# A change to a kernel

A Trainium2 kernel in raw Bass. Each change is traced through the code before it is run; then its result is given, and at the end why.

## The inputs

From the reference program:

~~~python
kernel_name = 'mk_decoder_postln_d2_seqx_r8_8f6f4b'
~~~

The reference program's inputs, by name, type and shape:

~~~text
x: float32 [4, 256, 128]
ctx_512: float32 [4, 256, 64]
L0_attn_W_qkv: float32 [384, 128]
L0_attn_W_out: float32 [128, 128]
L0_xattn_ln1_g: float32 [128]
L0_xattn_ln1_b: float32 [128]
L0_xattn_ln2_g: float32 [128]
L0_xattn_ln2_b: float32 [128]
L0_xattn_a1_wq: float32 [16, 128, 32]
L0_xattn_a1_wk: float32 [16, 128, 32]
L0_xattn_a1_wv: float32 [16, 128, 32]
L0_xattn_a1_li1_w: float32 [512, 128]
L0_xattn_a1_li1_b: float32 [128]
L0_xattn_a1_lnx_g: float32 [128]
L0_xattn_a1_lnx_b: float32 [128]
L0_xattn_a1_lny_g: float32 [128]
L0_xattn_a1_lny_b: float32 [128]
L0_xattn_a1_ln3_g: float32 [128]
L0_xattn_a1_ln3_b: float32 [128]
L0_xattn_a1_li2_w: float32 [128, 512]
L0_xattn_a1_li2_b: float32 [512]
L0_xattn_a1_li3_w: float32 [512, 128]
L0_xattn_a1_li3_b: float32 [128]
L0_xattn_a2_wq: float32 [16, 128, 32]
L0_xattn_a2_wk: float32 [16, 64, 32]
L0_xattn_a2_wv: float32 [16, 64, 32]
L0_xattn_a2_li1_w: float32 [512, 128]
L0_xattn_a2_li1_b: float32 [128]
L0_xattn_a2_lnx_g: float32 [128]
L0_xattn_a2_lnx_b: float32 [128]
L0_xattn_a2_lny_g: float32 [64]
L0_xattn_a2_lny_b: float32 [64]
L0_xattn_a2_ln3_g: float32 [128]
L0_xattn_a2_ln3_b: float32 [128]
L0_xattn_a2_li2_w: float32 [128, 512]
L0_xattn_a2_li2_b: float32 [512]
L0_xattn_a2_li3_w: float32 [512, 128]
L0_xattn_a2_li3_b: float32 [128]
L0_ffn_router_w: float32 [128, 16]
L0_ffn_router_b: float32 [16]
L0_ffn_w1: float32 [16, 128, 256]
L0_ffn_b1: float32 [16, 256]
L0_ffn_w2: float32 [16, 256, 128]
L0_ffn_b2: float32 [16, 128]
L1_attn_W_K: float32 [16, 64, 128]
L1_attn_W_Q: float32 [16, 64, 128]
L1_attn_W_V: float32 [16, 64, 128]
L1_attn_W_O: float32 [128, 1024]
L1_xattn_Wq: float32 [128, 128]
L1_xattn_bq: float32 [128]
L1_xattn_Wk: float32 [64, 128]
L1_xattn_bk: float32 [128]
L1_xattn_Wv: float32 [64, 128]
L1_xattn_bv: float32 [128]
L1_xattn_Wo: float32 [128, 128]
L1_xattn_bo: float32 [128]
L1_ffn_Wr: float32 [128, 8]
L1_ffn_W1: float32 [8, 128, 512]
L1_ffn_b1: float32 [8, 512]
L1_ffn_W2: float32 [8, 512, 128]
L1_ffn_b2: float32 [8, 128]
~~~

## The kernel

This version passes the check below. Parts that the changes do not touch are left out, as marked.

~~~python
import concourse.bass as bass
from concourse import mybir
from contextlib import ExitStack
import numpy as np
fp32 = mybir.dt.float32
bf16 = mybir.dt.bfloat16
f32r = mybir.dt.float32r
u32 = mybir.dt.uint32
ALU = mybir.AluOpType
ACT = mybir.ActivationFunctionType
AX = mybir.AxisListType
P = 128
NB, T, C, CC = 4, 256, 128, 64
TT = T // P
HEADS = 16
EPS = 1e-5
BUCKET = 64
HD0 = C // HEADS
# ... lines 19 to 38 left out
for _n, _w in [("ident", P), ("same_head", P), ("head_of", HEADS), ("later_key", 3 * P), ("earlier", P),
# ... lines 40 to 42 left out
def shape_constants():
    p, f = np.arange(P)[:, None], np.arange(P)[None, :]
    later = (p > f)
    parts = {
        "ident": p == f, "same_head": p // HD0 == f // HD0,
        "head_of": p // HD0 == np.arange(HEADS)[None, :],
# ... lines 49 to 63 left out
    "ctx": {"ctx_wk": (2 * CC, 512), "ctx_wv": (2 * CC, 512)},
    "a2": {"a2_wq": (C, 512), "a2_li1": (P, 512), "a2_li2": (C, 512), "a2_li3": (P, 512)},
    "m0": {"router": (C, E0), "ffn0_b2": (E0, C)},
    "l1": {"l1_wq": (C, 1024), "l1_wk": (C, 1024), "l1_wv": (C, 1024), "l1_wo": (P, 1024)},
    "lx": {"lx_wq": (C, C), "lx_wo": (P, 512)},
    "m1": {"router1": (C, E1), "ffn1_b2": (P, 4 * C)},
}
L1_IN_A1 = {"l1_wq": 0, "l1_wk": 1024, "l1_wv": 2048}
PARTS = 4
EXPERT_PARTS = {"ffn0_w1": E0 * I0 // PARTS, "ffn0_w2": 2 * E0 * C // PARTS,
                "ffn1_w1": E1 * I1 // PARTS, "ffn1_w2": 4 * E1 * C // PARTS}
ATTENTIONS = [
    dict(name="a1", d=32, scale=32 ** -0.5, kind="keep_later", wq="a1_wq", wk="a1_wk", wv="a1_wv", wo="a1_li1", group="a1"),
    dict(name="a2", d=32, scale=32 ** -0.5, kind="full", wq="a2_wq", wk="ctx_wk", wv="ctx_wv", wo="a2_li1", group="a2"),
    dict(name="l1", d=64, scale=1 / 8, kind="causal", wq="l1_wq", wk="l1_wk", wv="l1_wv", wo="l1_wo", group="l1"),
    dict(name="lx", d=32, scale=8 ** -0.5, kind="full", wq="lx_wq", wk="ctx_wk", wv="ctx_wv", wo="lx_wo", group="lx"),
]
A1, A2, L1, LX = range(4)
EXP_AND_LN = "natural_log_exp_and_others"
SHIFT_LAG = 9
TURN_AT, SUMS_AT, INVERT_AT, VALUES_AT, REFINE_AT, DIVIDE_AT = 6, 15, 16, 17, 17, 18
STACK_HEADS = 2 * NB * HEADS
OUT_AFTER = HEADS - UNIT + DIVIDE_AT + 1
UNIT_SLOTS = 6
FIRST = -14
UP_LAG = 2
M0_AT = STACK_HEADS + SHIFT_LAG
L1_AT = M0_AT + NB * E0 + UP_LAG
PAIRS = HEADS // 2
LAG = 3
# ... lines 94 to 99 stand in the diff
def context_step(b):
    return 20 if b < 2 else 9
def enter_at(b):
    return (FIRST + 8, HEADS - 10, 2 * HEADS - 9, 3 * HEADS - 10)[b]
def project_at(s):
    return HEADS * s - 8 if s else FIRST + 9
def values_step(s):
    return 17 if s == 0 else 14
def after_at(s):
    return HEADS * s + OUT_AFTER
def route_at(b):
    return after_at(NB + b) + 19 if b < 2 else after_at(2 * NB - 1) + 20
def settle_at(b):
    return M0_AT + E0 * (b + 1) + UP_LAG
def causal_in_at(b):
    return settle_at(b) + 5 if b < 2 else L1_AT + PAIRS * (b - 1) + 1
def causal_out_at(b):
    return L1_AT + PAIRS * b + 13
def cross_in_at(b):
    return L1_AT + PAIRS * b + 18 if b < 2 else LX_AT + HEADS * (b - 2) + 12
def cross_values_at(b):
    return LX_AT + HEADS * b + 4
def mix_at(b):
    return LX_AT + HEADS * b + OUT_AFTER
def head_of(slot):
    if 0 <= slot < STACK_HEADS:
        return slot
    if 0 <= slot - LX_AT < NB * HEADS:
        return STACK_HEADS + slot - LX_AT
    return None
# ... lines 130 to 132 left out
def stream_of(n):
    return n // HEADS if n < STACK_HEADS else LX * NB + (n - STACK_HEADS) // HEADS
def first_unit(s):
    return (s if s < 2 * NB else s - LX * NB + 2 * NB) * HEADS // UNIT
# ... lines 137 to 155 left out
    for slot in range(FIRST, LAST + 1):
# ... lines 157 to 159 left out
        back(slot)
def decoder(nc, A, out):
    ctx = ExitStack()
    with ctx:
        def sb(name, shape, dt=fp32):
            return ctx.enter_context(nc.sbuf_tensor(name, shape, dt))
        def sem(name):
            return ctx.enter_context(nc.semaphore(name))
        def per_batch(name, shape, n=NB, dt=fp32):
            return [sb(f"{name}{b}", shape, dt) for b in range(n)]
        W = {}
        for group, members in WEIGHTS.items():
            for n, (p, w) in members.items():
                if n not in L1_IN_A1 and group != "a1":
                    W[n] = sb("w_" + n, [p, w])
        a1_weights = sb("a1_weights", [P, 3072])
        for k, n in enumerate(WEIGHTS["a1"]):
            W[n] = a1_weights[:, 512 * k:512 * k + 512]
        for n, at in L1_IN_A1.items():
            W[n] = a1_weights[:, at:at + 1024]
        rows, cols, consts = sb("rows", [P, NROWS]), sb("cols", [P, NCOLS]), sb("consts", [P, NCONSTS])
        def row(n):
            return rows[:, ROWS[n][0]:ROWS[n][0] + ROWS[n][1]]
        def col(n, k=0, p=P):
            return cols[0:p, COLS[n][0] + k:COLS[n][0] + k + 1]
        def const(n):
            return consts[:, CONSTS[n][0]:CONSTS[n][0] + CONSTS[n][1]]
        ident = const("ident")
        pair_of16, later_pair16, first_of16, second_of16 = (sb(n, [P, P], bf16) for n in ("pair_of16", "later_pair16",
                                                                                         "first_of16", "second_of16"))
        X, R, Z, U = (per_batch(n, [P, TT, C]) for n in ("X", "R", "Z", "U"))
# ... lines 191 to 196 stand in the diff
        index8 = per_batch("index8_", [P, TT, 8], NB, u32)
        VB = [sb(f"VB{k}", [P, 2048]) for k in range(2)]
        OB = sb("OB", [P, 8, T])
        HE = sb("HE", [P, 2048])
        shift_cols = sb("shift_cols", [P, 4, TT, UNIT])
        shift_rows = sb("shift_rows", [P, 4, T], f32r)
        choice = shift_rows[3 * HD:3 * HD + UNIT, :, :]
        unit_sums, unit_inverse = sb("unit_sums", [P, 2, T]), sb("unit_inverse", [P, 2, T])
        negmax, sums, inverse = (sb(n, [P, 4, 4]) for n in ("negmax", "sums", "inverse"))
        arena_at = nc.sbuf_base() if callable(nc.sbuf_base) else nc.sbuf_base
        arena_at = -(-arena_at // 64) * 64
        sb("arena", [P, 20480 + 16])
        def arena(name, word, shape, dt=fp32):
            return nc.alloc_sbuf_tensor_at(name, shape, dt, offset=arena_at + 4 * word)
        place = [2048 * k for k in range(UNIT_SLOTS)]
        EXP_AT, PART_AT = 12288, 16384
        SQ = [arena(f"stacked_q{k}", place[k], [3 * HD + UNIT, UNIT, T], f32r) for k in range(UNIT_SLOTS)]
        SK = [arena(f"stacked_k{k}", place[k] + 1024, [3 * HD + UNIT, UNIT, T], f32r) for k in range(UNIT_SLOTS)]
        exps = arena("exps", EXP_AT, [P, EXPS, TT, T])
        halves = {n: arena(n, PART_AT + 1024 * k, [P, UNIT, T]) for k, n in enumerate(("q_hi", "q_lo", "k_hi", "k_lo"))}
        mask_parts = OB[:, 0:2, :].rearrange("p a b -> p (a b)")
        experts0 = [[arena(f"ffn0_w{k + 1}_{g}", place[2 + g] + 1024 * k, [P, 1024]) for k in range(2)] for g in range(PARTS)]
        hidden0 = [arena(f"hidden0_{k}", place[0] + 512 * k, [P, 2, T]) for k in range(4)]
        QC = [arena(f"causal_q{k}", (EXP_AT, PART_AT)[k], [P, PAIRS, T]) for k in range(2)]
        KC = [arena(f"causal_k{k}", (EXP_AT, PART_AT)[k] + 2048, [P, PAIRS, T]) for k in range(2)]
        PB = arena("causal_probs", place[0], [P, RING, 4, T])
        PT = arena("causal_turned", place[2], [P, TURNED, 2, 2 * T])
        LQ = [arena(f"packed_q{k}", place[4 + k], [P, UNIT, T], f32r) for k in range(2)]
        LK = [arena(f"packed_k{k}", place[4 + k] + 1024, [P, UNIT, T], f32r) for k in range(2)]
        compact = {"q_hi": YN[0], "q_lo": YN[1], "k_hi": U[0].rearrange("p t c -> p (t c)"),
                   "k_lo": U[1].rearrange("p t c -> p (t c)")}
# ... lines 228 to 242 left out
        def values(s, t, lo, hi):
            w = HEADS * ATTENTIONS[s // NB]["d"]
            return VB[s % 2][:, t * w + lo:t * w + hi]
        def cross_value(s, t, h):
            at = t * C + h * HD0
            return VB[s % 2][:, at:at + HD]
        work = [HE, arena("linear1", EXP_AT, [P, 2048]), HE, HE]
        QS, QN, K0B = ([carve(work[b], 256 * k, TT, C) for b in range(NB)] for k in range(3))
        V0B, CM = [carve(work[b], 768, TT, C + 1) for b in range(NB)], [carve(work[b], 1040, 3, C + HEADS) for b in range(NB)]
        QT, OT = ([carve(work[b], at, T) for b in range(NB)] for at in (1500, 1760))
        HB = [carve(HE, 1024 * k, 4, T) for k in range(2)]
        HX = [carve(HE, 512 * k, 8, SLOT) for k in range(4)]
        shifted0, expd0, combine0 = ([carve(small[b], at, TT, E0) for b in range(NB)] for at in (0, 32, 64))
        onehot0 = [carve(small[b], 96, TT, K0, E0) for b in range(NB)]
        combT = [Z[b][0:E0, :, :].rearrange("p t c -> p (t c)") for b in range(NB)]
        shifted1, expd1, chosen1 = ([carve(small[b], at, TT, E1) for b in range(NB)] for at in (0, 16, 32))
        onehot1 = [carve(small[b], 48, TT, 2, E1) for b in range(NB)]
        top8 = [carve(small[b], 224, TT, 8) for b in range(NB)]
        one, two = ([small[b][:, at:at + TT] for b in range(NB)] for at in (240, 242))
        SC = [ctx.enter_context(nc.psum_tensor(f"SC{k}", [P, 2, TT, T], fp32)) for k in range(2)]
        G = [ctx.enter_context(nc.psum_tensor(f"G{k}", [P, 512], fp32)) for k in range(2)]
        SM = ctx.enter_context(nc.psum_tensor("SM", [P, 512], fp32))
        SO = ctx.enter_context(nc.psum_tensor("SO", [P, 512], fp32))
        sc = [SC[k // 2][:, k % 2, :, :].rearrange("p t q -> p (t q)") for k in range(4)]
        RINGS = {"g": [g[:, :] for g in G], "unit": [SM[:, :]], "out": [SO[:, 0:T]], "up": sc[0:2],
                 "down": sc[2:4], "pair": [SO[:, :]]}
        bank_filled = {r: [sem(f"{r}_filled{k}") for k in range(len(banks))] for r, banks in RINGS.items()}
        bank_emptied = {r: [sem(f"{r}_emptied{k}") for k in range(len(banks))] for r, banks in RINGS.items()}
        weights_in = {group: sem("in_" + group) for group in WEIGHTS}
        consts_in, mask_parts_in, masks_made, tables_in = (sem(n) for n in ("consts_in", "mask_parts_in", "masks_made",
                                                                            "tables_in"))
        def per_batch_sem(name):
            return [sem(f"{name}{b}") for b in range(NB)]
# ... lines 276 to 282 stand in the diff
            per_batch_sem(n) for n in ("variance_ready", "rstd_ready", "z_ready", "u_ready", "bias_ready"))
        logits_shifted, logits_exp, chosen_ready, dispatch_ready, final_ready = (
            per_batch_sem(n) for n in ("logits_shifted", "logits_exp", "chosen_ready", "dispatch_ready", "final_ready"))
        keys_turned = per_batch_sem("keys_turned")
        hi_ready, compact_hi, compact_lo = (sem(n) for n in ("hi_ready", "compact_hi", "compact_lo"))
        packed_in, key_ones_in, packed_cleared = [sem(f"packed_in{u}") for u in range(4)], sem("key_ones_in"), sem("packed_cleared")
        stacked = [sem(f"stacked{k}") for k in range(UNIT_SLOTS)]
        choice_in = sem("choice_in")
        shifts_in = [sem(f"shifts_in{k}") for k in range(4)]
        experts_in = [[sem(f"experts{f}_in{g}") for g in range(PARTS)] for f in range(2)]
        shift_scores, head_max, head_scores, head_exp = (sem(n) for n in ("shift_scores", "head_max", "head_scores",
                                                                          "head_exp"))
        kept_ready, first_inverse, inverse_checked, sums_inverse = (
            sem(n) for n in ("kept_ready", "first_inverse", "inverse_checked", "sums_inverse"))
        scores_ready, max_ready, exp_ready, inverse_ready, probs_ready = (
            sem(n) for n in ("scores_ready", "max_ready", "exp_ready", "inverse_ready", "probs_ready"))
        hidden_ready = sem("hidden_ready")
        tile_number, tiles_of = {}, {r: 0 for r in RINGS}
        def bank_of(key):
            ring, n = tile_number[key]
            return ring, n % len(RINGS[ring]), n // len(RINGS[ring])
        def fill(pe, ring, key):
            tile_number[key] = (ring, tiles_of[ring])
            tiles_of[ring] += 1
            _, k, turn = bank_of(key)
            if turn >= 1:
                pe.wait_ge(bank_emptied[ring][k], turn)
            return RINGS[ring][k]
        def filled(key):
            ring, k, _ = bank_of(key)
            return bank_filled[ring][k], 1
        def wait_filled(eng, key):
            ring, k, turn = bank_of(key)
            eng.wait_ge(bank_filled[ring][k], turn + 1)
            return RINGS[ring][k]
        def emptied(key):
            ring, k, _ = bank_of(key)
            return bank_emptied[ring][k], 1
        def wait_emptied(eng, key):
            ring, k, turn = bank_of(key)
            eng.wait_ge(bank_emptied[ring][k], turn + 1)
# ... lines 324 to 328 left out
        with nc.Block() as block:
            @block.tensor
            def _(pe):
                mm = nc.tensor.matmul
                def transposed(key, src, width=C):
                    g = fill(pe, "g", key)
                    for t in range(TT):
                        last = nc.tensor.transpose(g[0:width, t * P:(t + 1) * P], src[:, t, :], ident)
                    last.then_inc(*filled(key))
# ... lines 338 to 340 left out
                def linear(b):
                    wait_weights(pe, "l0")
                    pe.wait_ge(turned_in[b], 16)
                    for t in range(TT):
                        g = fill(pe, "g", ("qkv", b, t))
                        mm(g[:, 0:3 * C], XN[b][:, t * P:(t + 1) * P], W["qkv"][:, :], start=True, stop=True)\
                            .then_inc(*filled(("qkv", b, t)))
# ... lines 348 to 350 left out
                    pe.wait_ge(ones_made, 2)
                    g = fill(pe, "g", ("ctx", b))
                    w, half = C + 1, slice(0, BUCKET)
                    mm(g[:, 0:w], K0B[b][half, 0, :], V0B[b][half, 0, :], start=True, stop=True)
                    mm(g[:, w:2 * w], K0B[b][:, 0, :], V0B[b][:, 0, :], start=True, stop=True)
                    mm(g[:, 2 * w:3 * w], K0B[b][:, 0, :], V0B[b][:, 0, :], start=True, stop=False)
                    mm(g[:, 2 * w:3 * w], K0B[b][half, 1, :], V0B[b][half, 1, :], start=False, stop=True)\
                        .then_inc(*filled(("ctx", b)))
# ... lines 359 to 365 left out
                    g = fill(pe, "g", ("num", b))
                    w = C + HEADS
                    for n in (1, 2, 3):
                        r, t = BUCKET * (n % 2), n // 2
                        last = mm(g[r:r + BUCKET, t * w:(t + 1) * w], QT[b][:, n * BUCKET:(n + 1) * BUCKET],
                                  CM[b][:, n - 1, :], start=True, stop=True)
                    last.then_inc(*filled(("num", b)))
# ... lines 373 to 378 left out
                    g = fill(pe, "g", ("wout", b))
                    for t in range(TT):
                        last = mm(g[:, t * C:(t + 1) * C], OT[b][:, t * P:(t + 1) * P], W["wout"][:, :], start=True, stop=True)
                    last.then_inc(*filled(("wout", b)))
# ... lines 383 to 389 left out
                def drawn(key, w, src, kr, m):
                    g = fill(pe, "g", key)
                    for k in range(2):
                        c = 2 * m + k
                        last = mm(g[:, k * T:(k + 1) * T], w[kr, c * P:(c + 1) * P], src[kr, :], start=True, stop=True)
                    last.then_inc(*filled(key))
                def drawn_values(key, src, w, kr, t, h=0):
                    g = fill(pe, "g", key)
                    mm(g[:, :], src[kr, t * P:(t + 1) * P], w[kr, h * 512:(h + 1) * 512], start=True, stop=True)\
                        .then_inc(*filled(key))
# ... lines 400 to 423 left out
                def project_out(s, t):
# ... lines 425 to 434 left out
                    g = fill(pe, "g", ("x", s, t))
                    for c in range(chunks):
                        last = mm(g[:, 0:C], OB[:, c0 + c, t * P:(t + 1) * P], W[at["wo"]][:, c * C:(c + 1) * C],
                                  start=c == 0, stop=c == chunks - 1)
                    last.then_inc(*filled(("x", s, t)))
                def after(s):
# ... lines 441 to 451 left out
                    for t in range(TT):
# ... lines 453 to 455 left out
                        g = fill(pe, "g", ("li3", s, t))
                        for c in range(4):
                            last = mm(g[:, 0:C], HB[s % 2][:, c, t * P:(t + 1) * P], W[name + "_li3"][:, c * C:(c + 1) * C],
                                      start=c == 0, stop=c == 3)
                        last.then_inc(*filled(("li3", s, t)))
# ... lines 461 to 463 left out
                    else:
# ... lines 465 to 469 left out
                        g = fill(pe, "g", ("r0", b))
                        for t in range(TT):
                            last = mm(g[:, t * E0:(t + 1) * E0], XN[b][:, t * P:(t + 1) * P], W["router"][:, :],
                                      start=True, stop=True)
                        last.then_inc(*filled(("r0", b)))
                def route(b):
                    yield 5
                    pe.wait_ge(chosen_ready[b], 1)
                    g = fill(pe, "g", ("cT", b))
                    for t in range(TT):
                        last = nc.tensor.transpose(g[0:E0, t * P:(t + 1) * P], combine0[b][:, t, :], ident)
                    last.then_inc(*filled(("cT", b)))
                    yield 6
                    wait_emptied(pe, ("cT", b))
                    g = fill(pe, "g", ("b2", b))
                    for t in range(TT):
                        last = mm(g[:, t * C:(t + 1) * C], combT[b][:, t * P:(t + 1) * P], W["ffn0_b2"][:, :],
                                  start=True, stop=True)
                    last.then_inc(*filled(("b2", b)))
# ... lines 489 to 509 left out
                def cross_in(b):
                    s = LX * NB + b
                    wait_weights(pe, "lx", "ctx")
                    wait_emptied(pe, ("T", b, 7))
                    g = fill(pe, "g", ("kq", s))
                    mm(g[:, 0:T], W["ctx_wk"][CC:P, 0:C], CTXT[b][CC:P, :], start=True, stop=True)
                    mm(g[:, T:2 * T], W["lx_wq"][:, :], XN[b][:, :], start=True, stop=True).then_inc(*filled(("kq", s)))
                    yield 1
                def cross_values(b):
                    s = LX * NB + b
                    g = fill(pe, "g", ("v", s))
                    for t in range(TT):
                        last = mm(g[:, t * C:(t + 1) * C], CTXT[b][CC:P, t * P:(t + 1) * P], W["ctx_wv"][CC:P, 0:C],
                                  start=True, stop=True)
                    last.then_inc(*filled(("v", s)))
                    yield 1
                def head_products(n):
                    s, U_, k = stream_of(n), n // UNIT, n % UNIT
                    if n == STACK_HEADS:
                        pe.wait_ge(exp_ready, NB * PAIRS)
                    if n >= 2:
                        pe.wait_ge(head_max, n - 1)
                    if n < STACK_HEADS:
                        if k == 0:
                            pe.wait_ge(stacked[U_ % UNIT_SLOTS], 96 * (U_ // UNIT_SLOTS + 1))
                        q, kk = SQ[U_ % UNIT_SLOTS][0:3 * HD, k, :], SK[U_ % UNIT_SLOTS][0:3 * HD, k, :]
                    else:
                        if k == 0:
                            pe.wait_ge(packed_in[U_ % 4], 16 * 6 * (s % NB + 1))
                        if n == STACK_HEADS:
                            pe.wait_ge(key_ones_in, 16 * 2)
                        r, c = slice(HD * k, HD * k + HD - 1), U_ % 4
                        q, kk = LQ[s % 2][r, c, :], LK[s % 2][r, c, :]
# ... lines 543 to 548 stand in the diff
                    for t in range(TT):
                        last = nc.tensor.transpose(g[0:UNIT, t * P:(t + 1) * P], shift_cols[:, U_ % 4, t, :], ident)
                    last.then_inc(*filled(("M", U_)))
                def transposed_products(n):
                    s, U_, k = stream_of(n), n // UNIT, n % UNIT
                    if n == 0:
                        pe.wait_ge(choice_in, 16 * UNIT_SLOTS)
                    if k == 0:
                        pe.wait_ge(shifts_in[U_ % 4], 16 * (U_ // 4 + 1))
                    if n >= 2:
                        pe.wait_ge(head_exp, n - 1)
                    if n < STACK_HEADS:
                        q, kk = SQ[U_ % UNIT_SLOTS][:, k, :], SK[U_ % UNIT_SLOTS][:, k, :]
                    else:
                        r, c = slice(HD * k, HD * k + HD), U_ % 4
                        q, kk = LQ[s % 2][r, c, :], LK[s % 2][r, c, :]
                    for t in range(TT):
                        last = mm(SC[1][:, n % 2, t, :], kk[:, t * P:(t + 1) * P], q, start=True, stop=True)
                    last.then_inc(head_scores, 1)
                ones = const("later_key")[:, P:P + HD]
                def unit_sum(U_):
                    n = UNIT * U_
                    g = fill(pe, "unit", ("S", U_))
                    if stream_of(n) // NB == A1:
                        pe.wait_ge(head_exp, n + UNIT)
                        for kt in range(TT):
                            for k in range(UNIT):
                                last = mm(g[HD * k:HD * k + HD, 0:T], ones, exps[:, (n + k) % EXPS, kt, :],
                                          start=kt == 0, stop=kt == TT - 1)
                    else:
                        pe.wait_ge(kept_ready, n + UNIT)
                        for k in range(UNIT):
                            last = mm(g[HD * k:HD * k + HD, 0:T], ones,
                                      kept[(n + k) % EXPS].rearrange("p t q -> p (t q)"), start=True, stop=True)
                    last.then_inc(*filled(("S", U_)))
                def unit_values(U_):
                    n = UNIT * U_
                    s = stream_of(n)
                    h0 = n % HEADS
# ... lines 588 to 594 left out
                    g = fill(pe, "out", ("O", U_))
# ... lines 596 to 600 left out
                    for first, end, kt, q0, w, masked in parts:
                        for k in range(UNIT):
# ... lines 603 to 605 left out
                            last = mm(g[HD * k:HD * k + HD, q0:q0 + w], v, src, start=first, stop=end)
                    last.then_inc(*filled(("O", U_)))
                def up0(i):
# ... lines 609 to 615 left out
                    g = fill(pe, "up", ("up", i))
                    for f in range(2):
                        at = (e % 4) * I0 + f * P
                        last = mm(g[:, f * T:(f + 1) * T], experts0[e // 4][0][:, at:at + P], XN[b][:, :],
                                  start=True, stop=True)
                    last.then_inc(*filled(("up", i)))
                def down0(i):
# ... lines 623 to 626 left out
                    g = fill(pe, "down", ("down", i))
                    for t in range(TT):
                        for f in range(2):
                            at = (2 * (e % 4) + f) * C
                            last = mm(g[:, t * C:(t + 1) * C], hidden0[i % 4][:, f, t * P:(t + 1) * P],
                                      experts0[e // 4][1][:, at:at + C], start=f == 0, stop=f == 1)
                    last.then_inc(*filled(("down", i)))
                def pair_scores(i):
                    b, c = divmod(i, PAIRS)
# ... lines 636 to 648 left out
                    for t in range(TT):
                        qs, w = slice(t * P, (t + 1) * P), (t + 1) * P
                        for j, r in enumerate(halves_of):
                            mm(s[:, j, t, 0:w], QC[b % 2][r, c, qs], KC[b % 2][r, c, 0:w], start=True, stop=False)
                        for of, later in ((pair_of16, later_pair16), (first_of16, second_of16)):
                            for j, r in enumerate(halves_of):
                                last = mm(s[:, j, t, qs], of[r, :], later[r, :], start=False, stop=of is first_of16)
                    last.then_inc(scores_ready, 1)
                def transpose_probs(i):
                    pe.wait_ge(probs_ready, i + 1)
                    for j in range(2):
                        g = fill(pe, ("unit", "g")[j], ("PT", i, j))
# ... lines 661 to 663 left out
                        last.then_inc(*filled(("PT", i, j)))
                def pair_values(u):
                    s = L1 * NB + u // 4
                    for i in (2 * u, 2 * u + 1):
                        for j in range(2):
                            wait_emptied(pe, ("PT", i, j))
# ... lines 670 to 675 left out
                    g = fill(pe, "pair", ("OC", u))
                    for side in ((0, 1), (2, 3)):
                        for first, kt, at_col, q0, width in CAUSAL_PARTS:
                            for k in side:
                                i, j = 2 * u + k // 2, k % 2
                                h, r, half = 2 * (i % PAIRS) + j, 64 * j, (k // 2) * T
                                last = mm(g[r:r + 64, half + q0:half + q0 + width], values(s, kt, h * 64, (h + 1) * 64),
                                          PT[:, i % TURNED, j, at_col:at_col + width], start=first, stop=not first)
                    last.then_inc(*filled(("OC", u)))
                def mix(b):
# ... lines 686 to 694 left out
                    g = fill(pe, "g", ("r1", b))
                    for t in range(TT):
                        last = mm(g[:, t * E1:(t + 1) * E1], XN[b][:, t * P:(t + 1) * P], W["router1"][:, :],
                                  start=True, stop=True)
                    last.then_inc(*filled(("r1", b)))
                    yield 12
                    pe.wait_ge(chosen_ready[b], 2)
                    g = fill(pe, "g", ("pos", b))
                    mm(g[:, 0:E1], const("earlier"), chosen1[b][:, 0, :], start=True, stop=True)
                    mm(g[:, E1:2 * E1], const("later_key")[:, P:2 * P], chosen1[b][:, 0, :], start=True, stop=False)
                    mm(g[:, E1:2 * E1], const("earlier"), chosen1[b][:, 1, :], start=False, stop=True)\
                        .then_inc(*filled(("pos", b)))
                    yield 15
                    pe.wait_ge(dispatch_ready[b], 1)
                    g = fill(pe, "g", ("buf", b))
                    for t in range(TT):
                        last = mm(g[:, :], X[b][:, t, :], PM[:, t, :, :].rearrange("p e s -> p (e s)"),
                                  start=t == 0, stop=t == TT - 1)
                    last.then_inc(*filled(("buf", b)))
                    for m in range(5):
                        if m < 4:
# ... lines 716 to 720 left out
                            g = fill(pe, "g", ("up1", b, m))
                            for k in range(2):
                                e = 2 * m + k
                                for f in range(4):
                                    to, at = (4 * k + f) * SLOT, k * I1 + f * P
                                    last = mm(g[:, to:to + SLOT], experts1[m][0][:, at:at + P],
                                              BUF[:, e * SLOT:(e + 1) * SLOT], start=True, stop=True)
                            last.then_inc(*filled(("up1", b, m)))
                        yield 17 + 2 * m
                        if m < 2:
                            pe.wait_ge(dispatch_ready[b], 2)
                            g = fill(pe, "g", ("PWT", b, m))
                            for k in range(2):
                                for t in range(TT):
                                    p2 = 2 * (2 * m + k)
                                    last = nc.tensor.transpose(
                                        g[:, k * T + t * P:k * T + (t + 1) * P],
                                        PW[:, t, p2:p2 + 2, :].rearrange("p e s -> p (e s)"), ident)
                            last.then_inc(*filled(("PWT", b, m)))
                        if m >= 1:
                            pe.wait_ge(hidden_ready, 4 * b + m)
                            g = fill(pe, "g", ("y", b, m - 1))
                            for f in range(4):
                                for k in range(2):
                                    at = (4 * k + f) * C
                                    last = mm(g[k * SLOT:(k + 1) * SLOT, 0:C], HX[m - 1][:, 4 * k + f, :],
                                              experts1[m - 1][1][:, at:at + C], start=f == 0, stop=f == 3)
                            last.then_inc(*filled(("y", b, m - 1)))
                    for t in range(TT):
                        yield 27 + t
                        for m in range(2):
                            wait_emptied(pe, ("PWT", b, m))
                        for m in range(4):
                            wait_emptied(pe, ("y", b, m))
                        g = fill(pe, "g", ("comb", b, t))
                        for m in range(4):
                            last = mm(g[:, 0:C], PWT[:, m, t * P:(t + 1) * P], YB[:, m, :], start=m == 0, stop=m == 3)
                        last.then_inc(*filled(("comb", b, t)))
# ... lines 759 to 764 stand in the diff
                        up0(slot - M0_AT)
                    if 0 <= slot - L1_AT < NB * PAIRS:
                        pair_scores(slot - L1_AT)
                def back(slot):
                    if unit_of(slot, SUMS_AT) is not None:
                        unit_sum(unit_of(slot, SUMS_AT))
                    if unit_of(slot, VALUES_AT) is not None:
                        unit_values(unit_of(slot, VALUES_AT))
                    if head_of(slot - SHIFT_LAG) is not None:
                        transposed_products(head_of(slot - SHIFT_LAG))
                    if 0 <= slot - M0_AT - UP_LAG < NB * E0:
                        down0(slot - M0_AT - UP_LAG)
                    i = slot - L1_AT - LAG
                    if 0 <= i < NB * PAIRS:
                        transpose_probs(i)
                    if 3 <= i < NB * PAIRS + 2 and i % 2 == 1:
                        pair_values(i // 2 - 1)
                through_slots(front, sides(linear, enter, project, after, route, settle, causal_in, causal_out, cross_in,
                                           cross_values, mix), back)
            @block.scalar
            def _(act):
                fn = nc.scalar.activation
                def copied(key, dst, src, scale=1.0):
                    g = wait_filled(act, key)
                    fn(dst, src(g), ACT.Copy, scale=scale).then_inc(*emptied(key))
                def affine(key, dst, g_name, b_name, p=P):
                    g = wait_filled(act, key)
                    fn(dst[0:p, :], g[0:p, 0:T], ACT.Identity, scale=col(g_name, p=p), bias=col(b_name, p=p))\
                        .then_inc(*emptied(key))
                def tokens_turned(b, n):
# ... lines 795 to 816 left out
                def enter(b):
# ... lines 818 to 821 left out
                    fn(XN[b][:, :], g[:, 0:T], ACT.Identity, scale=col("a1_lnx_g"), bias=col("a1_lnx_b"))\
                        .then_inc(*emptied(("T", b, 1)))
# ... lines 824 to 835 left out
                def after(s):
# ... lines 837 to 841 left out
                    for m in range(2):
# ... lines 843 to 846 left out
                        last.then_inc(*emptied(("li2", s, m)))
# ... lines 848 to 900 left out
                def shifts_turned(U_):
                    g = wait_filled(act, ("M", U_))
                    fn(shift_rows[0:UNIT, U_ % 4, :], g[0:UNIT, 0:T], ACT.Copy).then_inc(*emptied(("M", U_)))
                def gelu_up(i):
# ... lines 905 to 911 left out
                    last.then_inc(*emptied(("up", i)))
                def pair_exponentials(i):
                    if i >= RING:
                        wait_filled(act, ("PT", i - RING, 1))
# ... lines 916 to 922 left out
                def sums_drawn(U_):
# ... lines 924 to 927 left out
                    fn(unit_inverse[:, U_ % 2, :], g[:, 0:T], ACT.Ln).then_inc(*emptied(("S", U_)))
# ... lines 929 to 939 left out
                def front(slot):
# ... lines 941 to 944 left out
                    if slot == LX_AT:
                        nc.scalar.preload_act_table_set(EXP_AND_LN)
                    if 0 <= slot - L1_AT < NB * PAIRS:
                        pair_exponentials(slot - L1_AT)
                def back(slot):
# ... lines 950 to 956 left out
                    if 0 <= i < NB * PAIRS:
                        copied(("PT", i, 1), PT[:, i % TURNED, 1, 0:3 * P], lambda g: g[:, 0:3 * P])
                    if 3 <= i < NB * PAIRS + 2 and i % 2 == 1:
# ... lines 960 to 967 left out
            def _(dve):
# ... lines 969 to 1002 left out
                def residual(key, dst, other):
                    g = wait_filled(dve, key)
                    v.tensor_tensor(dst[:, :, :], g[:, 0:TT * C].rearrange("p (t c) -> p t c", c=C),
                                    other[:, :, :], ALU.add).then_inc(*emptied(key))
                    wait_emptied(dve, key)
                def residual_part(key, b, t, other):
                    g = wait_filled(dve, key)
                    v.tensor_tensor(R[b][:, t, :], g[:, 0:C], other[:, t, :], ALU.add).then_inc(*emptied(key))
                    wait_emptied(dve, key)
# ... lines 1012 to 1022 left out
                def linear(b):
                    for t in range(TT):
                        g = wait_filled(dve, ("qkv", b, t))
                        dve.wait_ge(kv_drawn[b], t + 1)
                        m = small[b][:, t * HEADS:(t + 1) * HEADS]
                        link(v.tensor_reduce(m, heads(g[:, 0:C]), axis=AX.X, op=ALU.max))
                        v.tensor_tensor(heads(QS[b][:, t, :]), heads(g[:, 0:C]),
                                        m.unsqueeze(2).to_broadcast([P, HEADS, HD0]), ALU.subtract)\
                            .then_inc(*emptied(("qkv", b, t)))
# ... lines 1032 to 1038 left out
                    v.tensor_tensor(heads(flat), heads(flat), s.unsqueeze(2).to_broadcast([P, TT * HEADS, HD0]),
# ... lines 1040 to 1046 left out
                    v.tensor_tensor(CM[b][:, :, C:C + HEADS], prod[:, :, C:C + 1].to_broadcast([P, 3, HEADS]),
                                    const("head_of").unsqueeze(1).to_broadcast([P, 3, HEADS]), ALU.mult)\
                        .then_inc(*emptied(("ctx", b)))
                    yield 3
                    g = wait_filled(dve, ("num", b))
                    dve.wait_ge(z_zeroed, b + 1)
                    for t, r0 in ((0, BUCKET), (1, 0)):
                        tile = g[r0:P, t * (C + HEADS):(t + 1) * (C + HEADS)]
                        s, r = small[b][r0:P, 96:112], small[b][r0:P, 112:128]
                        link(v.tensor_scalar(s, tile[:, C:C + HEADS], 1e-6, None, ALU.max))
                        link(v.reciprocal(r, s))
                        last = v.tensor_tensor(heads(Z[b][r0:P, t, :]), heads(tile[:, 0:C]),
                                               r.unsqueeze(2).to_broadcast([P - r0, HEADS, HD0]), ALU.mult)
                        if t == 0:
                            link(last)
                    last.then_inc(*emptied(("num", b)))
# ... lines 1063 to 1083 left out
                def project(s):
                    at = ATTENTIONS[s // NB]
                    for n, side in enumerate(("k", "q")):
                        for m in range(2):
# ... lines 1088 to 1091 left out
                            v.scalar_tensor_tensor(
# ... lines 1093 to 1095 left out
                                op0=ALU.mult, op1=ALU.subtract).then_inc(*emptied((side, s, m)))
                    for t in range(TT):
                        yield values_step(s) + t
                        g = wait_filled(dve, ("v", s, t))
                        v.tensor_copy(values(s, t, 0, 512), g[:, :]).then_inc(*emptied(("v", s, t)))
                def after(s):
# ... lines 1102 to 1124 left out
                    else:
# ... lines 1126 to 1128 left out
                        v.tensor_tensor(shifted0[b], g[:, 0:TT * E0].rearrange("p (t e) -> p t e", e=E0),
                                        row("router_b").unsqueeze(1).to_broadcast([P, TT, E0]), ALU.add)\
                            .then_inc(*emptied(("r0", b)))
# ... lines 1132 to 1170 left out
                def causal_in(b):
                    s = L1 * NB + b
                    for m in range(4):
                        yield m
                        g = wait_filled(dve, ("k", s, m))
                        v.tensor_copy(KC[b % 2][:, 2 * m:2 * m + 2, :].rearrange("p a b -> p (a b)"), g[:, :])\
                            .then_inc(*emptied(("k", s, m)))
                    for t in range(TT):
                        yield 6 + t
                        g = wait_filled(dve, ("v", s, t, 1))
                        v.tensor_copy(values(s, t, 512, 1024), g[:, :]).then_inc(*emptied(("v", s, t, 1)))
# ... lines 1182 to 1188 left out
                def cross_in(b):
# ... lines 1190 to 1198 left out
                    last.then_inc(*emptied(("kq", LX * NB + b)))
                    yield 1
                def cross_values(b):
                    s = LX * NB + b
                    g = wait_filled(dve, ("v", s))
                    v.tensor_tensor(VB[s % 2][:, 0:TT * C].rearrange("p (t c) -> p t c", c=C),
                                    g[:, 0:TT * C].rearrange("p (t c) -> p t c", c=C), over_tiles(row("bv")), ALU.add)\
                        .then_inc(*emptied(("v", s)))
                    yield 1
                def mix(b):
# ... lines 1209 to 1218 left out
                    v.tensor_copy(shifted1[b], g[:, 0:TT * E1].rearrange("p (t e) -> p t e", e=E1))\
                        .then_inc(*emptied(("r1", b)))
# ... lines 1221 to 1232 left out
                    v.scalar_tensor_tensor(shifted1[b].rearrange("p t e -> p (t e)"), g[:, 0:TT * E1], 1.0,
                                           chosen1[b].rearrange("p t e -> p (t e)"), op0=ALU.add, op1=ALU.mult)\
                        .then_inc(*emptied(("pos", b)))
# ... lines 1236 to 1249 left out
                    for m in range(5):
                        if m < 4:
# ... lines 1252 to 1254 left out
                            v.tensor_tensor(HX[m], g.rearrange("p (a s) -> p a s", s=SLOT),
                                            b1.unsqueeze(2).to_broadcast([P, 8, SLOT]), ALU.add)\
                                .then_inc(*emptied(("up1", b, m)))
                        if m >= 1:
                            yield 17 + 2 * m
                            g = wait_filled(dve, ("y", b, m - 1))
                            v.tensor_tensor(YB[:, m - 1, :], g[:, 0:C], W["ffn1_b2"][:, (m - 1) * C:m * C], ALU.add)\
                                .then_inc(*emptied(("y", b, m - 1)))
# ... lines 1263 to 1287 left out
                def divide(U_):
# ... lines 1289 to 1291 left out
                    v.scalar_tensor_tensor(OB[:, 4 * (s % 2) + U_ % 4, :], g, -1.0, unit_inverse[:, U_ % 2, :],
                                           op0=ALU.mult, op1=ALU.mult).then_inc(*emptied(("O", U_)))
                def weighted(i):
# ... lines 1295 to 1301 left out
                    last.then_inc(*emptied(("down", i)))
                def front(slot):
# ... lines 1304 to 1308 left out
                    if 0 <= i < NB * PAIRS:
                        pair_maxima(i)
                    if 0 <= i - 1 < NB * PAIRS:
                        pair_inverses(i - 1)
                def back(slot):
                    if unit_of(slot, REFINE_AT) is not None:
                        refine(unit_of(slot, REFINE_AT))
                    if unit_of(slot, DIVIDE_AT) is not None:
                        divide(unit_of(slot, DIVIDE_AT))
                    if 0 <= slot - M0_AT - UP_LAG < NB * E0:
                        weighted(slot - M0_AT - UP_LAG)
                    i = slot - L1_AT - LAG
                    if 0 <= i < NB * PAIRS:
                        if i >= TURNED:
                            wait_filled(dve, ("OC", (i - TURNED) // 2))
                        g = wait_filled(dve, ("PT", i, 0))
                        v.tensor_copy(PT[:, i % TURNED, 0, 0:3 * P], g[:, 0:3 * P]).then_inc(*emptied(("PT", i, 0)))
                through_slots(front, sides(linear, nothing, project, after, route, settle, causal_in, causal_out, cross_in,
                                           cross_values, mix), back)
            @block.gpsimd
            def _(pool):
                v = nc.gpsimd
                norms, links = [0] * NB, [0]
                def link(ins):
                    links[0] += 1
                    ins.then_inc(pool_chain, 1)
                    pool.wait_ge(pool_chain, links[0])
                def inverse_deviation(b, w=TT):
                    norms[b] += 1
                    pool.wait_ge(variance_ready[b], norms[b])
                    v.tensor_tensor(rstd[b][:, 0:w], variance[b][:, 0:w], const("minus_half")[:, 0:w], ALU.pow)\
                        .then_inc(rstd_ready[b], 1)
                def plus_row(dst, src, name):
                    pool.wait_ge(tables_in, 32)
                    return v.tensor_tensor(dst[:, :, :], src[:, :, :], row(name).unsqueeze(1).to_broadcast([P, TT, C]),
                                           ALU.add)
                for b in range(2):
# ... lines 1346 to 1351 stand in the diff
                    inverse_deviation(b, 2 * TT)
                    yield 6
                    inverse_deviation(b)
                    yield context_step(b)
                    inverse_deviation(b)
                def after(s):
                    a, b = divmod(s, NB)
                    pool.wait_ge(u_ready[b], a + 1)
                    plus_row(BIASED[b % 2], U[b], ("a1_li1_b", "a2_li1_b")[a]).then_inc(bias_ready[b], 1)
                    yield 2
                    inverse_deviation(b)
                    yield 7
                    link(plus_row(U[b], U[b], ("a1_li3_b", "a2_li3_b")[a]))
                    if a == A2:
                        link(v.tensor_tensor(U[b][:, :, :], U[b][:, :, :], X[b][:, :, :], ALU.add))
                    wait_emptied(pool, ("x", s, 1))
                    v.tensor_tensor(U[b][:, :, :], U[b][:, :, :], R[b][:, :, :], ALU.add).then_inc(bias_ready[b], 1)
                    yield 14
                    inverse_deviation(b)
                    if a == A1:
                        yield 17
                        inverse_deviation(b)
                def settle(b):
                    inverse_deviation(b)
                    yield 0
                def causal_out(b):
                    yield 1
                    inverse_deviation(b)
                def mix(b):
                    pool.wait_ge(z_ready[b], 7)
# ... lines 1382 to 1418 left out
                def front(slot):
# ... lines 1420 to 1424 left out
                    if 0 <= slot - L1_AT - 1 < NB * PAIRS:
# ... lines 1426 to 1434 left out
            def _(sp):
# ... lines 1436 to 1499 left out
                def cross_in(b):
                    s = LX * NB + b
                    for u in range(4):
                        yield 1 + u if b < 2 else 2 + 4 * u
                        wait_emptied(sp, ("kq", s))
                        if b >= 2:
                            sp.wait_ge(head_scores, STACK_HEADS + HEADS * (b - 2) + UNIT * (u + 1))
# ... lines 1507 to 1514 left out
                def front(slot):
                    if unit_of(slot, TURN_AT) is not None:
                        place_shifts(unit_of(slot, TURN_AT))
                    for g in range(PARTS):
# ... lines 1519 to 1527 left out
                        if slot == LX_AT + 8 + 4 * g:
                            wait_filled(sp, ("PT", NB * PAIRS - 1, 1))
# ... lines 1530 to 1534 left out
def arranged(x, ctx_512, **w):
# ... lines 1536 to 1539 left out
    def padded(a):
        out = np.zeros((*a.shape[:-1], HEADS, 32), a.dtype)
        out[..., :HD0] = a.reshape(*a.shape[:-1], HEADS, HD0)
# ... lines 1543 to 1575 left out
    table = np.zeros((P, NCOLS), x.dtype)
# ... lines 1577 to 1593 left out
~~~

## The check

Each version is built for the chip and then run in the instruction-level simulator with its race detector on. The run must end, and the outputs must be finite and agree with the reference within bounds. A version can fail by a data race, a semaphore race, a deadlock, NaN or inf, wrong values, a read of memory that it has not written, or a refusal by the build. The simulator fills memory that was never written with NaN and refuses most reads of bytes that still belong to an earlier tile.

## Change 1, to the kernel above

~~~diff
--- before.py
+++ after.py
@@ -94,6 +94,7 @@
 RING = LAG + 1
 TURNED = 4
 LX_AT = L1_AT + NB * PAIRS
+OCCUPIED = (LX_AT + 4, LX_AT + 47)
 LAST = LX_AT + HEADS * (NB - 1) + OUT_AFTER + 31
 def linear_at(b):
     return (FIRST, FIRST + 1, FIRST + 9, 10)[b]
@@ -191,6 +192,7 @@
         BIASED = per_batch("BIASED", [P, TT, C], 2)
         XN, YN = per_batch("XN", [P, T]), per_batch("YN", [P, T], 2)
         CTX, CTXT = per_batch("CTX", [P, TT, CC]), per_batch("CTXT", [P, T])
+        zeros = sb("zeros", [P, C + HEADS])
         stats, moments = per_batch("stats", [P, TT, 6]), per_batch("moments", [P, TT, 2])
         variance, rstd = per_batch("variance", [P, 2 * TT]), per_batch("rstd", [P, 2 * TT])
         small = per_batch("small", [P, 256])
@@ -276,7 +278,7 @@
         turned_in, x_in, ctx_in = (per_batch_sem(n) for n in ("turned_in", "x_in", "ctx_in"))
         out_stored, choice_made = sem("out_stored"), sem("choice_made")
         dve_chain, pool_chain = sem("dve_chain"), sem("pool_chain")
-        ones_made, z_zeroed = sem("ones_made"), sem("z_zeroed")
+        ones_made, z_zeroed, zeros_made = sem("ones_made"), sem("z_zeroed"), sem("zeros_made")
         kv_drawn, q_exp, q_normal, context_ready = (per_batch_sem(n) for n in ("kv_drawn", "q_exp", "q_normal",
                                                                                "context_ready"))
         variance_ready, rstd_ready, z_ready, u_ready, bias_ready = (
@@ -543,6 +545,11 @@
                     for t in range(TT):
                         last = mm(SC[0][:, n % 2, t, :], q[:, t * P:(t + 1) * P], kk, start=True, stop=True)
                     last.then_inc(shift_scores, 1)
+                def occupy(slot):
+                    key, half = ("zeros", slot), (C + HEADS) // 2
+                    g = fill(pe, "g", key)
+                    mm(g[:, 0:half], zeros[:, 0:C], zeros[:, 0:half], start=True, stop=True).then_inc(*filled(key))
+                    mm(g[:, 0:half], zeros[:, 0:C], zeros[:, 0:half], start=True, stop=True).then_inc(*emptied(key))
                 def turn_shifts(U_):
                     pe.wait_ge(head_max, UNIT * U_ + UNIT)
                     g = fill(pe, "unit", ("M", U_))
@@ -759,6 +766,10 @@
                 def front(slot):
                     if head_of(slot) is not None:
                         head_products(head_of(slot))
+                    if slot == OCCUPIED[0]:
+                        pe.wait_ge(zeros_made, 1)
+                    if OCCUPIED[0] <= slot < OCCUPIED[1]:
+                        occupy(slot)
                     if unit_of(slot, TURN_AT) is not None:
                         turn_shifts(unit_of(slot, TURN_AT))
                     if 0 <= slot - M0_AT < NB * E0:
@@ -1346,6 +1357,7 @@
                     v.memset(V0B[b][:, :, C:C + 1], 1.0).then_inc(ones_made, 1)
                 for b in range(NB):
                     v.memset(Z[b][0:BUCKET, 0, :], 0.0).then_inc(z_zeroed, 1)
+                v.memset(zeros[:, :], 0.0).then_inc(zeros_made, 1)
                 pool.wait_ge(consts_in, 16)
                 def linear(b):
                     yield 5
~~~

### Trace

1. The diff, hunk by hunk.
- Hunk 1: constant `OCCUPIED = (LX_AT + 4, LX_AT + 47)`, a range of 43 slots.
- Hunk 2: SBUF tensor `zeros`, `[P, C + HEADS]` = [128, 144] fp32, 576 bytes a partition, allocated before `arena`.
- Hunk 3: semaphore `zeros_made`.
- Hunk 4: `occupy(slot)` on PE: takes a tile of ring "g" (`G[0]`, `G[1]`), two matmuls into `g[:, 0:72]`, the first raising `g_filled[k]`, the second `g_emptied[k]`.
- Hunk 5: PE `front` waits `zeros_made >= 1` at slot `LX_AT + 4` and calls `occupy` in each slot of the range, after `head_products` and before `turn_shifts`.
- Hunk 6: GpSimd `memset` of `zeros` to 0.0, raising `zeros_made`.

2. Who writes `zeros` before the first read? `v.memset(zeros[:, :], 0.0).then_inc(zeros_made, 1)` covers all 144 columns on 128 partitions, in SBUF, which GpSimd may write. `pe.wait_ge(zeros_made, 1)` stands under `slot == OCCUPIED[0]`, ahead of the first `occupy`. One increment, one wait at 1. The reads `zeros[:, 0:128]` and `zeros[:, 0:72]` lie inside the memset. Its neighbours are the `Z` memsets before and `pool.wait_ge(consts_in, 16)` after, on other tensors. The read is covered and ordered.

3. Operands. `half = (128 + 16) // 2 = 72`. Stationary [128, 128] fp32, moving [128, 72] fp32, both SBUF from partition 0; output [128, 72] fp32 in PSUM, 288 bytes inside one 2 KiB bank of `G[k]` [128, 512]. The shapes agree with `lhsT.T @ rhs`. No PSUM tensor is added: `SC` 4 banks, `G` 2, `SM` 1, `SO` 1 remain 8.

4. Space. SBUF grows by 576 bytes; several allocations are left out, so the total cannot be formed. `arena_at` is taken from `nc.sbuf_base` after `zeros` and rounded to 64, so the arena offsets move with it. The printed `sem` lines give 18 ring semaphores, 18 per-batch sets of 4 and some sixty more, with one added.

5. Ring numbering. `fill` sets `tile_number[key] = (ring, tiles_of[ring])` as the PE program is traced; readers look a key up through `bank_of(key)`, so bank `n % 2` and turn `n // 2` move together for PE and readers. The 43 new tiles, an odd count, flip the bank of later tiles, for every engine alike. Each occupy tile raises `g_filled[k]` once and `g_emptied[k]` once, so the totals stay one per turn on each.

6. First access to the bank. Take occupy as tile n = 2m, bank 0, turn m. `fill` runs `pe.wait_ge(bank_emptied[ring][k], turn)`: `g_emptied0 >= m`. The reader of tile 2m − 2 supplies the m-th increment, on its reading instruction, as in `copied` with `.then_inc(*emptied(key))`. So the first matmul writes after that read has completed. That write-after-read closes on the wait in `fill`.

7. Can `g_emptied0 >= m` be met by the wrong increment, now that PE also raises it? Increment number m + 1 comes from occupy's second matmul, issued behind the wait for m. Increment m + 2 comes from the reader of tile 2m + 2, which waits `g_filled0 >= m + 2`, raised by a matmul issued behind `g_emptied0 >= m + 1`. The increments form one chain: fill m, empty m, fill m + 1. A later `wait_emptied(eng, key)` for turn j needs j + 1 and is met only once turn j's own increment has landed.

8. Late waits on `g_filled`. A reader of turn m − 1 waits `>= m` and must empty before occupy's fill raises m + 1. A `wait_filled` or `wait_emptied` issued late, as `wait_emptied(pe, ("PWT", b, m))` in `mix`, finds a larger value; the counts only rise, and the value first reached the threshold on the intended increment. The order of increments on each semaphore is fixed by step 7.

9. The two matmuls against each other. Both write `g[:, 0:72]` with no wait between them. The Trainium skill, "TensorE: Matmul & The Clock Gate", states that matmuls start and end in program order. The skill's warning on its PSUM page concerns different row tiles; both use all 128 rows at tile (0, 0). So `g_filled` rises before `g_emptied`, and both writes are zeros with `start=True`. No engine reads the tile, so no reader collides with the second write.

10. The next real tile in that bank, turn m + 1, waits `g_emptied0 >= m + 1`, which fires on completion of the second matmul; its reader waits `g_filled0 >= m + 2`. Does a reader see occupy's zeros as data? The printed "g" tiles of this phase write what their readers take: ("v", s) writes and reads `0:TT * C`, ("y", b, m) covers both `SLOT` halves of `0:C`, ("comb", b, t) writes `0:C`. Each opens with `start=True`. The ("num", b) tile with an unwritten corner belongs to `linear`, long before `LX_AT`.

11. Does occupy's `start=True` cut an open accumulation group? It clears the written-bits of the whole bank. Groups in "g" in this phase (`project_out`, ("pos", b), ("buf", b), ("y", b, m − 1), ("comb", b, t)) open and close between one `fill` and its `filled`, with no `yield` inside, and occupy is called from `front` between such blocks. Banks `SC`, `SM`, `SO` are untouched.

12. Deadlock, the real change in ordering. Before, a real tile waited for the real tile two back; now occupy, in `front` of slot s, waits for the emptying of a tile two positions back in the ring. Run slots: with no real "g" tile, `LX_AT + 4` takes n, `+5` takes n + 1, `+6` takes n + 2 and waits on PE's own increment from `+4`, already issued. With real tiles A, B in the sides of slot s − 1, the sequence is occupy(s − 1), A, B, occupy(s): occupy(s) waits for A's reader, and occupy(s + 1) or the next real tile waits for B's. With one real tile A: occupy(s) waits on occupy(s − 1), and the next fill waits for A's reader.

13. Can such a reader wait on PE work issued after the occupy? That needs a reader placed a slot or more after its fill, behind a wait on later PE output. `cross_values` has fill and read at the same step on PE and VectorE, before `yield 1`; ("y", b, m − 1) is filled and read after `yield 17 + 2 * m` on both. `cross_in` fills ("kq", s) before `yield 1` and VectorE empties it before `yield 1`. In these the reader sits in the slot of the fill, and what precedes it on its engine comes from that slot or earlier, where PE has issued everything ahead of occupy(s). The range ends at `LX_AT + 46`. The reader steps for ("up1", b, m), ("PWT", b, m), ("buf", b) and ("T", b, 7), and the order inside `through_slots`, are left out.

14. Weighing. Counts, operands and the initial write close on printed lines. The riskiest new access is occupy's first matmul into a bank that ScalarE or VectorE last read, closed by `pe.wait_ge(bank_emptied[ring][k], turn)` in `fill`. The remaining doubt is a cycle through a reader whose step is not printed; the printed readers show none. The outputs receive nothing from `occupy`. The forecast is a pass, with deadlock the likeliest alternative.

Verdict before the run: it passes the check (chance of passing: 80 in 100).

### Result

The version passed the check.

## Why change 1 passed

A near version failed with a data race:

~~~text
PsumBankConflict: PSUM bank conflict (core 0): Activation READ(SM) and the earlier PE WRITE(SM) both use PSUM bank 6, partitions 0-31, and nothing orders them: the earlier instruction is PE instruction #2734 and engine Activation is only synchronized with PE instructions through #2723.
Prior Instruction I-4343 :  PE Matmult out=[dt.float32@SM_set+256:[[512, 128], [1, 144]]] in=[dt.float32@zeros_set:[[144, 128], [1, 144]], dt.float32@zeros_set:[[144, 128], [1, 128]]] start_tensor_calc=True stop_tensor_calc=True tile_size=(128, 128) tile_position=(0, 0) 
[cut]
~~~

From that version to this one:

~~~diff
--- before.py
+++ after.py
@@ -546,6 +546,9 @@
                         last = mm(SC[0][:, n % 2, t, :], q[:, t * P:(t + 1) * P], kk, start=True, stop=True)
                     last.then_inc(shift_scores, 1)
-                def occupy():
-                    mm(SM[:, T:T + C + HEADS], zeros[:, 0:C], zeros[:, :], start=True, stop=True)
+                def occupy(slot):
+                    key, half = ("zeros", slot), (C + HEADS) // 2
+                    g = fill(pe, "g", key)
+                    mm(g[:, 0:half], zeros[:, 0:C], zeros[:, 0:half], start=True, stop=True).then_inc(*filled(key))
+                    mm(g[:, 0:half], zeros[:, 0:C], zeros[:, 0:half], start=True, stop=True).then_inc(*emptied(key))
                 def turn_shifts(U_):
                     pe.wait_ge(head_max, UNIT * U_ + UNIT)
@@ -766,7 +769,6 @@
                     if slot == OCCUPIED[0]:
                         pe.wait_ge(zeros_made, 1)
-                        wait_emptied(pe, ("PT", NB * PAIRS - 1, 0))
                     if OCCUPIED[0] <= slot < OCCUPIED[1]:
-                        occupy()
+                        occupy(slot)
                     if unit_of(slot, TURN_AT) is not None:
                         turn_shifts(unit_of(slot, TURN_AT))
~~~

The easiest place to break is the PSUM bank the filler matmuls write. The Trainium skill, "PSUM — Partial Sum Buffer", states the rule: two engines on one bank and quadrant at once collide even on disjoint columns, so the guard goes by bank, not by address.

In the near version `occupy` wrote `SM[:, T:T + C + HEADS]`, columns 256 to 399, which matches I-4343 (`SM_set+256`, 144 columns from `zeros`), with no increment. Its one wait on that bank, `wait_emptied(pe, ("PT", NB * PAIRS - 1, 0))`, covered that bank's reads up to that tile's, not the later ones. `SM` is the "unit" bank, which ScalarE keeps reading. The reader on partitions 0-31 is likely `shifts_turned`, reading `g[0:UNIT, 0:T]`. Its `wait_filled` covers PE only through the transposes of ("M", U_); the message gives #2723, while the filler is #2734.

This version makes the filler a tile of ring "g". `pe.wait_ge(bank_emptied[ring][k], turn)` in `fill` puts its first write after the last reader of that bank. The second matmul carries `.then_inc(*emptied(key))`, so the next tile's fill, and through `wait_filled` its reader, come after both writes. Each turn still raises `filled` and `emptied` once. `SM` now takes writes only between a `fill` and its `filled`. A run on the chip: not run.

The trace in hindsight. Steps 6 and 10 decided it: the wait in `fill` closes the write after the bank's last read, and the `emptied` increment on the second matmul orders the next tile. Recounted: 43 slots, 576 bytes, 72 columns, 288 bytes, 8 banks, last slot `LX_AT + 46`. Step 13 rested on left-out reader steps and on `through_slots`; the result settles that no cycle forms in the simulator. Step 4 could not form the space total and estimated the semaphores; the build accepted both. Step 10 checked only the printed "g" tiles.

To carry over. When filler matmuls added to a raw Bass kernel write a PSUM bank and quadrant that another engine also accesses, check that they are ordered after that engine's earlier accesses and before its later ones, as here, where the bank is taken and released through its own fill and empty semaphores, once each per turn; spare columns of such a bank are not free.
